# A change to a kernel

A Trainium2 kernel in Tile for eight cores. Each change is traced through the code before it is run; then its result is given, and at the end why.

## The inputs

From the reference program:

~~~python
kernel_name = 'mk_metaformer_d1_conv_nchw384_r4_7182b7'
~~~

The reference program's inputs, by name, type and shape, before any split over the cores:

~~~text
x: bfloat16 [32, 96, 56, 56]
L0_conv_Wf: bfloat16 [384, 96]
L0_conv_bf: bfloat16 [384]
L0_conv_Wv: bfloat16 [384, 96]
L0_conv_bv: bfloat16 [384]
L0_conv_Wp: bfloat16 [96, 384]
L0_conv_bp: bfloat16 [96]
L0_conv_sim_alpha: bfloat16 [1]
L0_conv_sim_beta: bfloat16 [1]
L0_ffn_W1: bfloat16 [384, 96]
L0_ffn_b1: bfloat16 [384]
L0_ffn_W2: bfloat16 [96, 384]
L0_ffn_b2: bfloat16 [96]
~~~

## The kernel

This version passes the check below.

~~~python
import ml_dtypes
import numpy as np
import concourse.bass as bass
import concourse.tile as tile
from concourse import mybir
from concourse.libnrt import PhysicalAddress, get_dma_mask_from_physical, logical_to_physical_core_id
BF = mybir.dt.bfloat16
F32 = mybir.dt.float32
F16 = mybir.dt.float16
I32 = mybir.dt.int32
I16 = mybir.dt.int16
AF = mybir.ActivationFunctionType
OP = mybir.AluOpType
X = mybir.AxisListType.X
NR = 8
NT = 1568
NQ = 784
TW = 112
GROUPS = list(range(8))
MAGIC = 0x5F3759DF
NTN = 8
B_AT = {6: [(0, 0.3)], 7: [(1, 0.3)], 8: [(2, 0.0), (3, 0.5)], 9: [(4, 0.0), (5, 0.5)], 10: [(6, 0.2), (7, 0.5)]}
C_AT = {8: [(0, 0.1)], 9: [(1, 0.1), (2, 0.4)], 10: [(3, 0.0), (4, 0.1), (5, 0.2)], 11: [(6, 0.0), (7, 0.5)]}
def input_shard_spec():
    return {"x": (None, None, "hbm", None)}
def _bf_table():
    cols = {}
    parts = []
    at = 0
    def put(name, arr):
        nonlocal at
        full = np.zeros((128, arr.shape[1]), np.float32)
        full[: arr.shape[0]] = arr
        cols[name] = (at, at + arr.shape[1])
        at += arr.shape[1]
        parts.append(full)
    put("ident", np.eye(128))
    pool = np.zeros((TW, 7, 16))
    for i in range(7):
        for k in range(TW):
            row, col = 4 * i + k // 28, k % 28
            pool[k, i, (row // 7) * 4 + col // 7] = 1.0
    put("pool", pool.reshape(TW, -1))
    head = np.zeros((128, 3, 8))
    for j in range(3):
        for p in range(128):
            head[p, j, (128 * j + p) // 48] = 1.0
    put("head", head.reshape(128, -1))
    sel = np.zeros((96, 255))
    sel[:, 127] = 1.0
    put("sel", sel)
    put("ones", np.ones((128, 128)))
    return np.concatenate(parts, 1).astype(ml_dtypes.bfloat16), cols
def _f32_table():
    ind1 = np.zeros((128, 76), np.float32)
    ind1[:76] = 1.0 / (76 * 96)
    ind2 = np.zeros((128, 96), np.float32)
    for o in range(95):
        for k in range(95):
            if o // 19 == k // 19:
                ind2[k, o] = 1.0 / (19 * 384)
    return np.concatenate([np.eye(128, dtype=np.float32), ind1, ind2, np.ones((128, 128), np.float32)], 1)
def _sel_table():
    t = np.zeros((8, NR, 2), np.float32)
    for p in range(8):
        for r in range(NR):
            img = 4 * r + p // 2
            g = img // 6
            lo = (4 * r) // 6
            if g < 5:
                t[p, r, g - lo] = 1.0
    return t.reshape(8, NR * 2)
def kernel(tc, ins, outs):
    nc = tc.nc
    out_d = outs[0]
    bft, bcol = _bf_table()
    cb_d = nc.inline_tensor(bft)
    cf_d = nc.inline_tensor(_f32_table())
    cs_d = nc.inline_tensor(_sel_table())
    one_d = nc.inline_tensor(np.ones((1, NT), ml_dtypes.bfloat16))
    scr = nc.dram_tensor("ln_scr", [2 * NR, 28, 56], BF, kind="Internal")
    recv = nc.dram_tensor("recv_buf", [NR, 8, 96, NT], BF, kind="Internal")
    pid_sp = nc.sync.partition_id()
    from contextlib import ExitStack
    with ExitStack() as es:
        es.enter_context(nc.allow_low_precision(reason="bf16 data"))
        es.enter_context(nc.allow_non_contiguous_dma(reason="small weights"))
        const = es.enter_context(tc.sbuf_pool(name="const", bufs=1))
        work = es.enter_context(tc.sbuf_pool(name="work", bufs=2))
        small = es.enter_context(tc.sbuf_pool(name="small", bufs=3))
        keep = es.enter_context(tc.sbuf_pool(name="keep", bufs=1))
        big = es.enter_context(tc.psum_pool(name="big", bufs=2))
        lps = es.enter_context(tc.psum_pool(name="lps", bufs=1))
        smp = es.enter_context(tc.psum_pool(name="smp", bufs=2))
        def bigt():
            return big.tile([128, 1024], F32, name="ps_big")
        def lt():
            return lps.tile([128, 1024], F32, name="ps_l")
        def trt():
            return smp.tile([128, 512], F32, name="ps_sm")[:].bitcast(BF)
        def smt():
            return smp.tile([128, 512], F32, name="ps_sm")
        cb = const.tile([128, bft.shape[1]], BF, name="cb")
        nc.sync.dma_start(out=cb[:], in_=cb_d[:, :])
        c = lambda n: cb[:, bcol[n][0]:bcol[n][1]]
        ident = c("ident")
        poolind = c("pool").rearrange("p (i m) -> p i m", m=16)
        headind = c("head").rearrange("p (j h) -> p j h", h=8)
        sel = c("sel")
        ones = c("ones")
        def load_x(r, after=None):
            xt = keep.tile([96, NT], BF, name=f"xt{r}")
            q = pid_sp // 2
            src = ins["x"][bass.ds(q + 4 * r, 1), :, :, :].rearrange("o c h w -> (o c) (h w)")
            if after is not None:
                nc.vector.tensor_copy(xt[0:1, 0:1], after[0:1, 0:1])
            nc.sync.dma_start(out=xt[:], in_=src)
            return xt
        xts = [None] * NR
        xts[0] = load_x(0)
        wf = const.tile([48, 8, 97], BF, name="wf")
        wv = const.tile([48, 8, 97], BF, name="wv")
        nc.sync.dma_start(out=wf[:, :, 0:96], in_=ins["L0_conv_Wf"][:, :].rearrange("(h p) c -> p h c", p=48))
        nc.scalar.dma_start(out=wf[:, :, 96], in_=ins["L0_conv_bf"][:].rearrange("(h p) -> p h", p=48))
        cf = const.tile([128, 128 + 76 + 96 + 128], F32, name="cf")
        nc.sync.dma_start(out=cf[:], in_=cf_d[:, :])
        identf, ind1, ind2, onesf = cf[:, 0:128], cf[:, 128:204], cf[:, 204:300], cf[:, 300:428]
        nc.sync.dma_start(out=wv[:, :, 0:96], in_=ins["L0_conv_Wv"][:, :].rearrange("(h p) c -> p h c", p=48))
        nc.scalar.dma_start(out=wv[:, :, 96], in_=ins["L0_conv_bv"][:].rearrange("(h p) -> p h", p=48))
        wp = const.tile([96, 384], BF, name="wp")
        nc.sync.dma_start(out=wp[:], in_=ins["L0_conv_Wp"][:, :])
        w1 = const.tile([76, 5, 96], BF, name="w1")
        nc.sync.dma_start(out=w1[:], in_=ins["L0_ffn_W1"][0:380, :].rearrange("(g p) c -> p g c", p=76))
        w2 = const.tile([96, 384], BF, name="w2")
        nc.sync.dma_start(out=w2[:], in_=ins["L0_ffn_W2"][:, :])
        W1T = const.tile([97, 384], BF, name="W1T")
        nc.scalar.dma_start(out=W1T[96:97, :], in_=ins["L0_ffn_b1"][:].unsqueeze(0))
        vec = const.tile([128, 4], BF, name="vec")
        nc.scalar.dma_start(out=vec[0:96, 0:1], in_=ins["L0_conv_bp"][:].unsqueeze(1))
        nc.scalar.dma_start(out=vec[0:96, 1:2], in_=ins["L0_ffn_b2"][:].unsqueeze(1))
        nc.scalar.dma_start(out=vec[:, 2:3], in_=ins["L0_conv_sim_alpha"][:].unsqueeze(0).to_broadcast([128, 1]))
        nc.scalar.dma_start(out=vec[:, 3:4], in_=ins["L0_conv_sim_beta"][:].unsqueeze(0).to_broadcast([128, 1]))
        selt = const.tile([128, NR * 2], F32, name="selt")
        nc.sync.dma_start(out=selt[:], in_=cs_d[bass.ds(pid_sp, 1), :].to_broadcast([128, NR * 2]))
        bp = const.tile([96, 1], F32, name="bp")
        nc.vector.tensor_copy(bp[:], vec[0:96, 0:1])
        b2 = const.tile([96, 1], F32, name="b2")
        nc.vector.tensor_copy(b2[:], vec[0:96, 1:2])
        alpha = const.tile([128, 1], F32, name="alpha")
        nc.vector.tensor_copy(alpha[:], vec[:, 2:3])
        hbeta = const.tile([128, 1], F32, name="hbeta")
        nc.vector.tensor_scalar(hbeta[:], vec[:, 3:4], 0.5, None, op0=OP.mult)
        NB = 2
        xnq = [const.tile([97, NT + 16], BF, name=f"xnq{i}") for i in range(NB)]
        xnT = [const.tile([112, 14 * 98 + 32], BF, name=f"xnT{i}") for i in range(NB)]
        sqb = [const.tile([128, 3, NT + 16], BF, name=f"sqb{i}") for i in range(1)]
        tnb = [const.tile([97, NT], BF, name=f"tnb{i}") for i in range(NTN)]
        bdb = [const.tile([97, 1032], BF, name=f"bdb{i}") for i in range(2)]
        pmb = [const.tile([128, 128], BF, name=f"pmb{i}") for i in range(2)]
        nc.gpsimd.memset(sqb[0][:, :, NT:], 0.0)
        for i in range(NB):
            nc.vector.memset(xnq[i][:, NT:], 0.0)
            nc.sync.dma_start(out=xnq[i][96:97, 0:NT], in_=one_d[:, :])
            nc.gpsimd.memset(xnT[i][:, 13 * 98:], 0.0)
            nc.gpsimd.memset(xnT[i][:, :].rearrange("p (a b) -> p a b", b=2)[:, 48:686:49, 1], 0.0)
        for i in range(2):
            nc.gpsimd.memset(bdb[i][:], 0.0)
            nc.gpsimd.memset(pmb[i][:, 96:], 0.0)
        for i in range(NTN):
            nc.sync.dma_start(out=tnb[i][96:97, :], in_=one_d[:, :])
        WfT = const.tile([97, 384], BF, name="WfT")
        Qm = const.tile([97, 8, 128], BF, name="Qm")
        MT = const.tile([97, 8, 97], BF, name="MT")
        W2T = const.tile([128, 3, 96], BF, name="W2T")
        def center(w, np_, ng, name):
            s = small.tile([np_, ng], F32, name=f"cs_{name}")
            nc.vector.tensor_reduce(s[:], w, axis=X, op=OP.add)
            nc.vector.tensor_scalar(s[:], s[:], -1.0 / 96, None, op0=OP.mult)
            nc.vector.tensor_tensor(w, w, s[:].unsqueeze(2).to_broadcast([np_, ng, 96]), op=OP.add)
        def prep_f():
            center(wf[:, :, 0:96], 48, 8, "wf")
            tr = trt()
            for h in range(8):
                nc.tensor.transpose(tr[0:97, h * 48:h * 48 + 48], wf[:, h, :], ident[0:48, 0:48])
            nc.scalar.copy(WfT[:], tr[0:97, 0:384])
            ps = bigt()
            for h in range(8):
                nc.tensor.matmul(ps[0:97, h * 128:h * 128 + 97], wf[:, h, :], wf[:, h, :], start=True, stop=True)
            nc.vector.memset(Qm[:, :, 97:], 0.0)
            nc.scalar.copy(Qm[:, :, 0:97], ps[0:97, :].rearrange("p (h c) -> p h c", h=8)[:, :, 0:97])
        def prep_v():
            center(wv[:, :, 0:96], 48, 8, "wv")
            tr = trt()
            for h in range(8):
                nc.tensor.transpose(tr[0:48, h * 96:h * 96 + 96], wp[:, h * 48:h * 48 + 48], ident[0:96, 0:96])
            wpT = const.tile([48, 8, 96], BF, name="wpT")
            nc.scalar.copy(wpT[:].rearrange("p h o -> p (h o)"), tr[0:48, 0:768])
            ps = bigt()
            for h in range(8):
                nc.tensor.matmul(ps[0:97, h * 128:h * 128 + 96], wv[:, h, :], wpT[:, h, :], start=True, stop=True)
            nc.gpsimd.memset(MT[:, :, 96:97], 0.0)
            nc.gpsimd.memset(MT[96:97, :, 96:97], 1.0)
            nc.scalar.copy(MT[:, :, 0:96], ps[0:97, :].rearrange("p (h c) -> p h c", h=8)[:, :, 0:96])
        def prep_ffn():
            rs1 = small.tile([76, 5], F32, name="rs1")
            nc.vector.tensor_reduce(rs1[:], w1[:], axis=X, op=OP.add)
            ps = smt()
            nc.tensor.matmul(ps[0:76, 0:5], ind1[0:76, :], rs1[:], start=True, stop=True)
            mn1 = small.tile([76, 5], F32, name="mn1")
            nc.vector.tensor_copy(mn1[:], ps[0:76, 0:5])
            z1 = work.tile([76, 5, 96], F32, name="z1", bufs=1)
            nc.vector.tensor_tensor(z1[:], w1[:], mn1[:].unsqueeze(2).to_broadcast([76, 5, 96]), op=OP.subtract)
            s1 = const.tile([76, 5, 96], BF, name="s1w")
            nc.scalar.activation(s1[:], z1[:], AF.Sign)
            center(s1[:], 76, 5, "w1")
            tr = trt()
            for g in range(5):
                nc.tensor.transpose(tr[0:96, g * 76:g * 76 + 76], s1[:, g, :], ident[0:76, 0:76])
            nc.scalar.copy(W1T[0:96, 0:380], tr[0:96, 0:380])
            nc.vector.memset(W1T[0:96, 380:384], 0.0)
            rs2 = small.tile([96, 1], F32, name="rs2")
            nc.vector.tensor_reduce(rs2[:], w2[:], axis=X, op=OP.add)
            ps = smt()
            nc.tensor.matmul(ps[0:96, 0:1], ind2[0:96, :], rs2[:], start=True, stop=True)
            mn2 = small.tile([96, 1], F32, name="mn2")
            nc.vector.tensor_scalar(mn2[:], ps[0:96, 0:1], -1.0, None, op0=OP.mult)
            s2 = const.tile([96, 384], BF, name="s2w")
            nc.scalar.activation(s2[:], w2[:], AF.Sign, bias=mn2[:])
            tr = trt()
            for j in range(3):
                nc.tensor.transpose(tr[:, j * 96:j * 96 + 96], s2[:, j * 128:j * 128 + 128], ident[0:96, 0:96])
            nc.scalar.copy(W2T[:].rearrange("p j o -> p (j o)"), tr[:, 0:288])
            nc.vector.memset(W2T[:, :, 95:96], 0.0)
        def rsqrt(v, shape, name, out=None):
            n = shape
            y = small.tile(n, F32, name=f"rq_y{name}")
            a = small.tile(n, F32, name=f"rq_a{name}")
            full = tuple(slice(None) for _ in n)
            vi, yi = v.bitcast(I32), y[full].bitcast(I32)
            nc.vector.tensor_scalar(yi, vi, 1, None, op0=OP.logical_shift_right)
            nc.vector.tensor_scalar(yi, yi, -1.0, float(MAGIC), op0=OP.mult, op1=OP.add)
            for it in range(2):
                nc.vector.tensor_tensor(a[full], y[full], y[full], op=OP.mult)
                nc.vector.scalar_tensor_tensor(a[full], a[full], -0.5, v, op0=OP.mult, op1=OP.mult)
                dst = y[full] if (it == 0 or out is None) else out
                nc.vector.scalar_tensor_tensor(dst, a[full], 1.5, y[full], op0=OP.add, op1=OP.mult)
            return y
        def ln_stats(srcs, slots, eps, eng, nm):
            n = 28 * len(srcs)
            sqs = []
            for src in srcs:
                sq = work.tile([96, NT], BF, name="lnsq")
                if eng is None:
                    nc.vector.tensor_tensor(sq[:, 0:1120], src[:, 0:1120], src[:, 0:1120], op=OP.mult)
                    nc.gpsimd.tensor_tensor(sq[:, 1120:], src[:, 1120:], src[:, 1120:], op=OP.mult)
                elif eng is nc.scalar:
                    nc.scalar.activation(sq[:], src, AF.Square)
                else:
                    eng.tensor_tensor(sq[:], src, src, op=OP.mult)
                sqs.append(sq[:])
            st = smt()
            for c0, group in ((56, sqs), (0, srcs)):
                for k, src in enumerate(group):
                    for j in range(28):
                        R = 28 * k + j
                        nc.tensor.matmul(st[:, c0:c0 + 56], sel[0:96, 127 - R:255 - R], src[:, j * 56:j * 56 + 56],
                                         start=R == 0, stop=R == n - 1)
            m2 = small.tile([n, 56], F32, name="m2")
            nc.scalar.activation(m2[:], st[0:n, 0:56], AF.Square, scale=1.0 / 96)
            v = small.tile([n, 56], F32, name="var")
            nc.vector.scalar_tensor_tensor(v[:], st[0:n, 56:112], 1.0 / 96, m2[:], op0=OP.mult, op1=OP.subtract)
            nc.vector.tensor_scalar(v[:], v[:], 0.0, eps, op0=OP.max, op1=OP.add)
            rb = small.tile([n, 56], BF, name="rbf")
            rsqrt(v[:], [n, 56], "ln", out=rb[:])
            for k, slot in enumerate(slots):
                nc.sync.dma_start(out=scr[slot, :, :], in_=rb[28 * k:28 * k + 28, :])
        def ln_load(slot, nm):
            bc = work.tile([96, NT], BF, name="lnbc" + nm, bufs=3 if nm == "a" else 2)
            nc.sync.dma_start(out=bc[:], in_=scr[slot, :, :].rearrange("a b -> (a b)").unsqueeze(0).to_broadcast([96, NT]))
            return bc
        def mm784(ps, M, lhsT, rhs, **kw):
            nc.tensor.matmul(ps[0:M, 0:512], lhsT, rhs[:, 0:512], **kw)
            nc.tensor.matmul(ps[0:M, 512:784], lhsT, rhs[:, 512:784], **kw)
        def local_max(pm, np_, name):
            m = small.tile([np_, 1], F32, name=f"lm_{name}")
            nc.vector.tensor_reduce(m[:], pm, axis=X, op=OP.max)
            ps = smt()
            nc.tensor.transpose(ps[0:1, 0:np_], m[:], identf[0:np_, 0:np_])
            o = keep.tile([1, 1], F32, name=f"lmo_{name}")
            nc.vector.tensor_reduce(o[:], ps[0:1, 0:np_], axis=X, op=OP.max)
            return o
        e1 = [keep.tile([1, 8, 1], F32, name=f"e1_{r}") for r in range(NR)]
        e2 = [keep.tile([1, 8, 1], F32, name=f"e2_{r}") for r in range(NR)]
        SG1 = keep.tile([128, 5], F32, name="SG1")
        SG2 = keep.tile([128, 5], F32, name="SG2")
        tts, y2s, hs = [None] * NR, [None] * NR, [None] * NR
        bc1, bc2, a1out, rns = [None] * NR, [None] * NR, [None] * NR, [None] * NR
        def stage_a0(rs, eng=nc.gpsimd):
            ln_stats([xts[r][:] for r in rs], [2 * r for r in rs], 1e-6, eng, "a")
        def stage_a1(r):
            xt = xts[r]
            bc = bc1[r]
            xq = xnq[r % NB]
            v = lambda a: a.rearrange("c (a q b) -> c q a b", q=2, b=28)
            for q in range(2):
                nc.vector.tensor_tensor(xq[0:96, q * NQ:(q + 1) * NQ].rearrange("c (a b) -> c a b", b=28),
                                        v(xt[:])[:, q], v(bc[:])[:, q], op=OP.mult)
            yield
            xT = xnT[r % NB]
            tr = bigt()[:].bitcast(BF)
            for i in range(14):
                o = (i // 7) * 1024 + (i % 7) * 98
                nc.tensor.transpose(tr[:, o:o + 97], xq[0:97, i * TW:i * TW + 128], ident[0:97, 0:97])
            nc.scalar.copy(xT[:, 0:14 * 98].rearrange("p (q i c) -> p q i c", q=2, c=98)[:, :, :, 0:97],
                           tr[0:112, :].rearrange("p (q f) -> p q f", q=2)[:, :, 0:686]
                           .rearrange("p q (i c) -> p q i c", c=98)[:, :, :, 0:97])
            yield
            ps = smt()
            for q in range(2):
                for i in range(7):
                    k = (7 * q + i) * 98
                    nc.tensor.matmul(ps[:, q * 16:q * 16 + 16], xT[:, k:k + 128], poolind[0:112, i, :],
                                     start=i == 0, stop=i == 6)
            xp = small.tile([97, 32], BF, name="xp")
            nc.scalar.activation(xp[:], ps[0:97, 0:32], AF.Copy, scale=1.0 / 49)
            yield
            ps = smt()
            for h in range(8):
                nc.tensor.matmul(ps[:, h * 32:h * 32 + 32], Qm[:, h, :], xp[:], start=True, stop=True)
            gs = small.tile([97, 8, 32], F32, name="gs")
            nc.scalar.copy(gs[:].rearrange("p h m -> p (h m)"), ps[0:97, 0:256])
            yield
            prod = small.tile([97, 32, 8], BF, name="prod")
            nc.vector.tensor_tensor(prod[:].rearrange("p m h -> p h m"), gs[:],
                                    xp[:].unsqueeze(1).to_broadcast([97, 8, 32]), op=OP.mult)
            ps = smt()
            for q in range(2):
                nc.tensor.matmul(ps[:, q:q + 1], prod[:, q * 16:q * 16 + 16, :].rearrange("p m h -> p (m h)"),
                                 ones[0:97, 0:1], start=True, stop=True)
            yield
            ssq = small.tile([128, 2], F32, name="ssq")
            nc.vector.tensor_scalar(ssq[:], ps[:, 0:2], 1e-24, None, op0=OP.max)
            rs = rsqrt(ssq[:], [128, 2], "g")
            yield
            D = small.tile([128, 2, 128], F32, name="D")
            for q in range(2):
                nc.vector.tensor_scalar(D[:, q, :], identf, rs[:, q:q + 1], alpha[:], op0=OP.mult, op1=OP.mult)
            ps = smt()
            nc.tensor.matmul(ps[:, 0:256], onesf, D[:].rearrange("p q k -> p (q k)"), start=True, stop=True)
            gt = small.tile([97, 32, 8], mybir.dt.float16, name="gt")
            nc.vector.tensor_tensor(gt[:], gs[:].rearrange("p h m -> p m h"),
                                    ps[0:97, 0:256].rearrange("p (m h) -> p m h", h=8), op=OP.mult)
            a1out[r] = (xp, gt)
            yield
        def stage_a1d(r):
            sq = sqb[0]
            xq = xnq[r % NB]
            for j in range(3):
                for s in range(2):
                    ps = bigt()
                    mm784(ps, 128, WfT[:, j * 128:(j + 1) * 128], xq[0:97, s * NQ:(s + 1) * NQ], start=True, stop=True)
                    nc.scalar.activation(sq[:, j, s * NQ:(s + 1) * NQ], ps[:, 0:784], AF.Square)
                    yield
            ps = smt()
            for i in range(14):
                for j in range(3):
                    nc.tensor.matmul(ps[:, i * 8:i * 8 + 8], sq[:, j, i * TW:i * TW + 128], headind[:, j, :],
                                     start=j == 0, stop=j == 2)
            nv = small.tile([112, 112], F32, name="nv")
            nc.vector.tensor_scalar(nv[:], ps[0:112, 0:112], 1e-24, None, op0=OP.max)
            rn = rsqrt(nv[:], [112, 112], "n")
            rns[r] = rn[:]
            yield
        def stage_a2(r):
            xp, gt = a1out[r]
            rn = rns[r]
            xq, xT, xt = xnq[r % NB], xnT[r % NB], xts[r]
            tt = tts[r] = xt
            mx = small.tile([112, 14, 8], F32, name="mx")
            mks = []
            for q in range(2):
                L = lt()
                for i in range(7):
                    k = (7 * q + i) * TW
                    nc.tensor.matmul(L[:, i * 128:i * 128 + 128], xq[0:97, k:k + 128],
                                     gt[:, q * 16:q * 16 + 16, :].rearrange("p m h -> p (m h)"), start=True, stop=True)
                Lv = L[0:112, 0:896].rearrange("p (i m h) -> p i m h", m=16, h=8)
                mq = mx[:, 7 * q:7 * q + 7, :]
                nc.vector.tensor_reduce(mq, Lv.rearrange("p i m h -> p i h m"), axis=X, op=OP.max)
                mk = work.tile([112, 7, 16, 8], BF, name="mk")
                nc.vector.tensor_tensor(mk[:], Lv, mq.unsqueeze(2).to_broadcast([112, 7, 16, 8]), op=OP.is_equal)
                mks.append(mk)
                yield
            co = small.tile([112, 112], F32, name="co")
            nc.vector.tensor_tensor(co[:], mx[:].rearrange("p i h -> p (i h)"), rn, op=OP.mult)
            th = small.tile([112, 112], F32, name="th")
            nc.scalar.activation(th[:], co[:], AF.Tanh, scale=0.5, bias=hbeta[0:112, :])
            sim = small.tile([112, 14, 8], BF, name="sim")
            nc.vector.tensor_scalar(sim[:].rearrange("p i h -> p (i h)"), th[:], 0.5, 0.5, op0=OP.mult, op1=OP.add)
            Ss = []
            for q in range(2):
                S = work.tile([112, 7, 16, 8], BF, name="S")
                nc.vector.tensor_tensor(
                    S[:], mks[q][:], sim[:, 7 * q:7 * q + 7, :].unsqueeze(2).to_broadcast([112, 7, 16, 8]), op=OP.mult)
                Ss.append(S[:].rearrange("p i m h -> p i (m h)"))
            yield
            v = lambda a: a.rearrange("c (a q b) -> c q a b", q=2, b=28)
            STs = []
            for q in range(2):
                Sf = Ss[q]
                ps = smt()
                for i in range(7):
                    k = (7 * q + i) * 98
                    nc.tensor.matmul(ps[:, 0:128], xT[:, k:k + 128], Sf[:, i, :], start=i == 0, stop=i == 6)
                bdv = bdb[q][:].rearrange("p (h k) -> p h k", k=129)[:, :, 0:128].rearrange("p h (m e) -> p h m e", e=8)[:, :, :, 0]
                nc.vector.tensor_tensor(bdv, ps[0:97, 0:128].rearrange("p (m h) -> p h m", h=8),
                                        xp[:, q * 16:q * 16 + 16].unsqueeze(1).to_broadcast([97, 8, 16]), op=OP.add)
                tr = lt()[:].bitcast(BF)
                for i in range(7):
                    nc.tensor.transpose(tr[:, i * TW:i * TW + TW], Sf[:, i, :], ident[0:112, 0:112])
                ST = work.tile([128, NQ], BF, name="ST")
                nc.scalar.copy(ST[:], tr[:, 0:NQ])
                STs.append(ST)
                yield
            for q in range(2):
                ST, bd = STs[q], bdb[q]
                ps = smt()
                for h in range(8):
                    nc.tensor.matmul(ps[:, 0:97], bd[:, h * 128:h * 128 + 128], MT[:, h, :], start=h == 0, stop=h == 7)
                ri = small.tile([128, 1], F32, name="ri")
                nc.vector.reciprocal(ri[:], ps[:, 96:97])
                pm = pmb[q]
                nc.scalar.activation(pm[:, 0:96], ps[:, 0:96], AF.Copy, scale=ri[:])
                ps = lt()
                xv = v(xt[:])[:, q]
                nc.tensor.matmul(ps[0:96, 0:512], pm[:, 0:96], ST[:, 0:512], start=True, stop=False)
                nc.tensor.matmul(ps[0:96, 0:504], ident[0:96, 0:96], xv[:, 0:18], start=False, stop=False)
                nc.tensor.matmul(ps[0:96, 504:512], ident[0:96, 0:96], xv[:, 18, 0:8], start=False, stop=True)
                nc.tensor.matmul(ps[0:96, 512:784], pm[:, 0:96], ST[:, 512:784], start=True, stop=False)
                nc.tensor.matmul(ps[0:96, 512:532], ident[0:96, 0:96], xv[:, 18, 8:28], start=False, stop=False)
                nc.tensor.matmul(ps[0:96, 532:784], ident[0:96, 0:96], xv[:, 19:28], start=False, stop=True)
                nc.scalar.activation(xv, ps[0:96, 0:784].rearrange("c (a b) -> c a b", b=28), AF.Identity, bias=bp[:])
                yield
        def stage_l2(r):
            ln_stats([tts[r][:]], [2 * r + 1], 1e-5, None, "b")
            bc2[r] = ln_load(2 * r + 1, "b")
        def stage_a3(r, cc):
            tt = tts[r]
            bc = bc2[r]
            tn = tnb[r % NTN]
            nc.gpsimd.tensor_tensor(tn[0:96, :], tt[:], bc[:], op=OP.mult)
            yield
            pm = small.tile([128, 6], F32, name="pm1")
            for s in range(2):
                for j in range(3):
                    ps = bigt()
                    mm784(ps, 128, W1T[:, j * 128:(j + 1) * 128], tn[:, s * NQ:(s + 1) * NQ], start=True, stop=True)
                    nc.vector.tensor_reduce(pm[:, 2 * j + s:2 * j + s + 1], ps[:, 0:784], axis=X, op=OP.max,
                                            apply_absolute_value=True)
                    yield
            o = local_max(pm[:], 128, f"a{r}")
            inc = cc.remote_dma_broadcast_einops(e1[r][:], o[:], remote_sem=cc.sems[r], repeat="R p f -> S p R f")
            cc.wait_inc(cc.sems[r], inc, acquire=[e1[r][:]])
            yield
        def group_scale(g, e, SG, name):
            pieces = []
            lo, hi = 12 * g, 12 * g + 12
            for r in range(NR):
                a, b = max(lo, 8 * r), min(hi, 8 * r + 8)
                if a < b:
                    pieces.append((r, a - 8 * r, b - 8 * r))
            t = small.tile([1, 4], F32, name=f"gm_{name}")
            for k, (r, a, b) in enumerate(pieces):
                nc.vector.tensor_reduce(t[:, k:k + 1], e[r][:, a:b, 0], axis=X, op=OP.max)
            gm = small.tile([1, 4], F32, name=f"gs_{name}")
            nc.vector.tensor_reduce(gm[:, 0:1], t[:, 0:len(pieces)], axis=X, op=OP.max)
            nc.vector.tensor_scalar(gm[:, 1:2], gm[:, 0:1], 1e-5, None, op0=OP.add)
            nc.vector.tensor_scalar(gm[:, 2:3], gm[:, 0:1], 1e-30, None, op0=OP.max)
            rc = small.tile([1, 2], F32, name=f"gr_{name}")
            nc.vector.reciprocal(rc[:], gm[:, 1:3])
            nc.vector.tensor_scalar(rc[:, 1:2], rc[:, 1:2], 128.0 - 1e-5, None, op0=OP.mult)
            sc = small.tile([1, 1], F32, name=f"gc_{name}")
            nc.vector.scalar_tensor_tensor(sc[:], rc[:, 0:1], 128.0, rc[:, 1:2], op0=OP.mult, op1=OP.min)
            ps = smt()
            nc.tensor.matmul(ps[:, 0:1], onesf[0:1, :], sc[:], start=True, stop=True)
            nc.vector.tensor_copy(SG[:, g:g + 1], ps[:, 0:1])
        def round_scale(r, SG, name):
            lo, hi = (4 * r) // 6, (4 * r + 3) // 6
            if lo == hi:
                return SG[:, lo:lo + 1]
            t = small.tile([128, 1], F32, name=f"rsc_{name}")
            nc.vector.tensor_scalar(t[:], SG[:, lo:lo + 1], selt[:, 2 * r:2 * r + 1], None, op0=OP.mult)
            if hi < 5:
                nc.vector.scalar_tensor_tensor(t[:], SG[:, hi:hi + 1], selt[:, 2 * r + 1:2 * r + 2], t[:],
                                               op0=OP.mult, op1=OP.add)
            return t[:]
        def stage_b(r, cc):
            s1 = round_scale(r, SG1, "b")
            tn = tnb[r % NTN]
            y2 = keep.tile([96, NT], BF, name=f"y2_{r}")
            y2s[r] = y2
            pm = small.tile([96, 2], F32, name="pm2")
            for s in range(2):
                hq = work.tile([128, 3, NQ], BF, name="hq")
                for j in range(3):
                    ps = bigt()
                    mm784(ps, 128, W1T[:, j * 128:(j + 1) * 128], tn[:, s * NQ:(s + 1) * NQ], start=True, stop=True)
                    nc.scalar.activation(hq[:, j, :], ps[:, 0:784], AF.Gelu, scale=s1)
                    yield
                ps = bigt()
                for j in range(3):
                    mm784(ps, 96, W2T[:, j, :], hq[:, j, :], start=j == 0, stop=j == 2)
                if r < 4:
                    nc.scalar.activation(y2[:, s * NQ:(s + 1) * NQ], ps[0:96, 0:784], AF.Identity, bias=b2[:])
                else:
                    nc.vector.tensor_scalar(y2[:, s * NQ:(s + 1) * NQ], ps[0:96, 0:784], b2[:], None, op0=OP.add)
                nc.vector.tensor_reduce(pm[:, s:s + 1], y2[:, s * NQ:(s + 1) * NQ], axis=X, op=OP.max,
                                        apply_absolute_value=True)
                yield
            o = local_max(pm[:], 96, f"b{r}")
            sem = cc.sems[NR + r]
            inc = cc.remote_dma_broadcast_einops(e2[r][:], o[:], remote_sem=sem, repeat="R p f -> S p R f")
            cc.wait_inc(sem, inc, acquire=[e2[r][:]])
            yield
        def stage_c(r, cc):
            s2 = round_scale(r, SG2, "c")
            ot = y2s[r]
            nc.vector.tensor_scalar(ot[:], y2s[r][:], s2[0:96], None, op0=OP.mult)
            (nc.gpsimd if r < 5 else nc.vector).tensor_tensor(ot[:], ot[:], tts[r][:], op=OP.add)
            sem = cc.sems[2 * NR + r]
            for arm in tc.SwitchCoreId([mybir.EngineType.Pool], n=128):
                rank = arm.logical % 8
                pa0 = None
                me = arm.pa
                root = PhysicalAddress.from_phys(logical_to_physical_core_id(arm.logical - rank), node_id=arm.node_id_4)
                if rank:
                    mask = get_dma_mask_from_physical(me.phys, root.phys)
                    cc.remote_dma(recv[r, rank, :, :], ot[:], remote_sem=sem, pid=root.pnc, routing_id=root.rid,
                                  dma_engine_mask=mask)
                else:
                    tot = 0
                    for k in range(1, 8):
                        ph = logical_to_physical_core_id(arm.logical + k)
                        tot += bin(get_dma_mask_from_physical(ph, me.phys)).count("1")
                    cc.wait_inc(sem, tot, acquire=[recv[r, :, :, :]])
            dst = out_d[4 * r, :, 0:28, :].rearrange("c h w -> c (h w)")
            nc.sync.dma_start(out=dst, in_=ot[:], cond=pid_sp == 0)
            for k in range(1, 8):
                img, half = 4 * r + k // 2, k % 2
                dst = out_d[img, :, 28 * half:28 * half + 28, :].rearrange("c h w -> c (h w)")
                nc.sync.dma_start(out=dst, in_=recv[r, k, :, :], cond=pid_sp == 0)
        with tc.collective(replica_groups=[GROUPS], sems=3 * NR,
                           shared_outs=[*[e[:] for e in e1], *[e[:] for e in e2], recv[:, :, :, :]]) as cc:
            def weave(gens):
                live = [[g[0], 0, g[1], g[2] if len(g) > 2 else 0.0] for g in gens]
                while live:
                    live.sort(key=lambda t: t[3] + (1 - t[3]) * t[1] / t[2])
                    t = live[0]
                    try:
                        next(t[0])
                        t[1] += 1
                    except StopIteration:
                        live.remove(t)
            def chain(*gs):
                for g in gs:
                    yield from g()
            scaled = set()
            def later_b(b):
                for g in sorted({(4 * b) // 6, min((4 * b + 3) // 6, 4)}):
                    if ("1", g) not in scaled:
                        scaled.add(("1", g))
                        group_scale(g, e1, SG1, "1")
                yield
                yield from stage_b(b, cc)
            def later_c(b):
                for g in sorted({(4 * b) // 6, min((4 * b + 3) // 6, 4)}):
                    if ("2", g) not in scaled:
                        scaled.add(("2", g))
                        group_scale(g, e2, SG2, "2")
                stage_c(b, cc)
                yield
            def sched(t):
                gens, dense = [], []
                if 0 <= t - 1 < NR:
                    gens.append((stage_a2(t - 1), 7))
                if 0 <= t < NR:
                    gens.append((stage_a1(t), 7))
                weave(gens)
                if 3 <= t + 1 < NR:
                    bc1[t + 1] = ln_load(2 * t + 2, "a")
                if 0 <= t - 1 < NR:
                    stage_l2(t - 1)
                if 0 <= t < NR:
                    dense.append((stage_a1d(t), 7))
                if 0 <= t - 2 < NR:
                    dense.append((stage_a3(t - 2, cc), 9, 0.6))
                for r, at in B_AT.get(t, []):
                    dense.append((later_b(r), 11, at))
                for r, at in C_AT.get(t, []):
                    dense.append((later_c(r), 1, at))
                weave(dense)
            stage_a0([0], nc.vector)
            bc1[0] = ln_load(0, "a")
            prep_f()
            for r in range(1, 4):
                xts[r] = load_x(r)
            stage_a0([1], nc.scalar)
            stage_a0([2, 3], nc.scalar)
            for r in range(1, 3):
                bc1[r] = ln_load(2 * r, "a")
            prep_v()
            for r in range(4, NR):
                xts[r] = load_x(r, bc1[0])
            for t in range(12):
                sched(t)
                if t == 0:
                    prep_ffn()
                if t == 1:
                    stage_a0([4, 5])
                if t == 2:
                    stage_a0([6, 7])
~~~

## The check

Each version is built for the chip and then run in the instruction-level simulator with its race detector on. The run must end, and the outputs must be finite and agree with the reference within bounds. A version can fail by a data race, a semaphore race, a deadlock, NaN or inf, wrong values, a read of memory that it has not written, or a refusal by the build. The simulator fills memory that was never written with NaN and refuses most reads of bytes that still belong to an earlier tile. Tile gives a tile its slot at its first write; tiles of one tag take their slots in the order in which the code first writes them, while other ready work may be reordered; a deadlock over slots is found when the kernel is built. The race detector takes semaphore waits and drains, with what follows from them, as order. Queue order serves between TensorE's matmuls and transposes, except in the row-tile case below; on another engine it does not order a compute instruction's write after an earlier compute instruction's read, whatever the distance. It also counts as data races, when nothing orders them, two engines on one PSUM bank and 32-partition quadrant, reads included; two matmuls from different row tiles of one tiling mode into one bank and quadrant; and two Pool instructions in which different Q7 cores both read or both write the same 16 partitions, the cores being counted from each operand's start partition. A wait on an engine's compute instruction covers its earlier compute instructions. Most reads of SBUF or PSUM bytes last written under another tensor's name are refused, padding included.

## Change 1, to the kernel above

~~~diff
--- before.py
+++ after.py
@@ -19,8 +19,9 @@
 GROUPS = list(range(8))
 MAGIC = 0x5F3759DF
 NTN = 8
-B_AT = {6: [(0, 0.3)], 7: [(1, 0.3)], 8: [(2, 0.0), (3, 0.5)], 9: [(4, 0.0), (5, 0.5)], 10: [(6, 0.2), (7, 0.5)]}
-C_AT = {8: [(0, 0.1)], 9: [(1, 0.1), (2, 0.4)], 10: [(3, 0.0), (4, 0.1), (5, 0.2)], 11: [(6, 0.0), (7, 0.5)]}
+B_AT = {6: [(0, 0.5)], 7: [(1, 0.5)], 8: [(2, 0.3)], 9: [(3, 0.0), (4, 0.3), (5, 0.6)], 10: [(6, 0.0), (7, 0.4)]}
+C_AT = {8: [(0, 0.1)], 9: [(1, 0.1), (2, 0.3)], 10: [(3, 0.1), (4, 0.3), (5, 0.5)], 11: [(6, 0.0), (7, 0.5)]}
+PEB = 7
 def input_shard_spec():
     return {"x": (None, None, "hbm", None)}
 def _bf_table():
@@ -78,6 +79,10 @@
     cf_d = nc.inline_tensor(_f32_table())
     cs_d = nc.inline_tensor(_sel_table())
     one_d = nc.inline_tensor(np.ones((1, NT), ml_dtypes.bfloat16))
+    rs_np = np.zeros((28, 28, 96), np.float32)
+    for j in range(28):
+        rs_np[j, j] = 1.0
+    rs_d = nc.inline_tensor(rs_np.reshape(28, -1).astype(ml_dtypes.bfloat16))
     scr = nc.dram_tensor("ln_scr", [2 * NR, 28, 56], BF, kind="Internal")
     recv = nc.dram_tensor("recv_buf", [NR, 8, 96, NT], BF, kind="Internal")
     pid_sp = nc.sync.partition_id()
@@ -150,6 +155,8 @@
         nc.vector.tensor_copy(alpha[:], vec[:, 2:3])
         hbeta = const.tile([128, 1], F32, name="hbeta")
         nc.vector.tensor_scalar(hbeta[:], vec[:, 3:4], 0.5, None, op0=OP.mult)
+        rowsel = const.tile([28, 28, 96], BF, name="rowsel")
+        nc.sync.dma_start(out=rowsel[:].rearrange("p a b -> p (a b)"), in_=rs_d[:, :])
         NB = 2
         xnq = [const.tile([97, NT + 16], BF, name=f"xnq{i}") for i in range(NB)]
         xnT = [const.tile([112, 14 * 98 + 32], BF, name=f"xnT{i}") for i in range(NB)]
@@ -272,6 +279,8 @@
             nc.vector.tensor_scalar(v[:], v[:], 0.0, eps, op0=OP.max, op1=OP.add)
             rb = small.tile([n, 56], BF, name="rbf")
             rsqrt(v[:], [n, 56], "ln", out=rb[:])
+            if not slots:
+                return rb
             for k, slot in enumerate(slots):
                 nc.sync.dma_start(out=scr[slot, :, :], in_=rb[28 * k:28 * k + 28, :])
         def ln_load(slot, nm):
@@ -442,13 +451,26 @@
                 nc.scalar.activation(xv, ps[0:96, 0:784].rearrange("c (a b) -> c a b", b=28), AF.Identity, bias=bp[:])
                 yield
         def stage_l2(r):
+            if r >= PEB:
+                rb = ln_stats([tts[r][:]], [], 1e-5, nc.vector, "b")
+                tn = tnb[r % NTN]
+                for s in range(2):
+                    ps = bigt()
+                    for j in range(14):
+                        o = 56 * j if j < 9 else 512 + 56 * (j - 9)
+                        nc.tensor.matmul(ps[0:96, o:o + 56], rowsel[:, 14 * s + j, :], rb[:], start=True, stop=True)
+                    for lo, hi, o in ((0, 504, 0), (504, 784, 512)):
+                        nc.vector.tensor_tensor(tn[0:96, s * NQ + lo:s * NQ + hi], tts[r][:, s * NQ + lo:s * NQ + hi],
+                                                ps[0:96, o:o + hi - lo], op=OP.mult)
+                return
             ln_stats([tts[r][:]], [2 * r + 1], 1e-5, None, "b")
             bc2[r] = ln_load(2 * r + 1, "b")
         def stage_a3(r, cc):
             tt = tts[r]
             bc = bc2[r]
             tn = tnb[r % NTN]
-            nc.gpsimd.tensor_tensor(tn[0:96, :], tt[:], bc[:], op=OP.mult)
+            if r < PEB:
+                nc.gpsimd.tensor_tensor(tn[0:96, :], tt[:], bc[:], op=OP.mult)
             yield
             pm = small.tile([128, 6], F32, name="pm1")
             for s in range(2):
@@ -528,28 +550,30 @@
             nc.vector.tensor_scalar(ot[:], y2s[r][:], s2[0:96], None, op0=OP.mult)
             (nc.gpsimd if r < 5 else nc.vector).tensor_tensor(ot[:], ot[:], tts[r][:], op=OP.add)
             sem = cc.sems[2 * NR + r]
+            gather(r, cc, ot, sem, [k for k in range(1, 8) if r < NR - 1 or k < 4])
+            dst = out_d[4 * r, :, 0:28, :].rearrange("c h w -> c (h w)")
+            nc.sync.dma_start(out=dst, in_=ot[:], cond=pid_sp == 0)
+        def gather(r, cc, src, sem, ranks):
+            lo, hi = ranks[0], ranks[-1] + 1
             for arm in tc.SwitchCoreId([mybir.EngineType.Pool], n=128):
                 rank = arm.logical % 8
-                pa0 = None
                 me = arm.pa
                 root = PhysicalAddress.from_phys(logical_to_physical_core_id(arm.logical - rank), node_id=arm.node_id_4)
-                if rank:
+                if rank in ranks:
                     mask = get_dma_mask_from_physical(me.phys, root.phys)
-                    cc.remote_dma(recv[r, rank, :, :], ot[:], remote_sem=sem, pid=root.pnc, routing_id=root.rid,
+                    cc.remote_dma(recv[r, rank, :, :], src[:], remote_sem=sem, pid=root.pnc, routing_id=root.rid,
                                   dma_engine_mask=mask)
-                else:
+                elif rank == 0:
                     tot = 0
-                    for k in range(1, 8):
+                    for k in ranks:
                         ph = logical_to_physical_core_id(arm.logical + k)
                         tot += bin(get_dma_mask_from_physical(ph, me.phys)).count("1")
-                    cc.wait_inc(sem, tot, acquire=[recv[r, :, :, :]])
-            dst = out_d[4 * r, :, 0:28, :].rearrange("c h w -> c (h w)")
-            nc.sync.dma_start(out=dst, in_=ot[:], cond=pid_sp == 0)
-            for k in range(1, 8):
+                    cc.wait_inc(sem, tot, acquire=[recv[r, lo:hi, :, :]])
+            for k in ranks:
                 img, half = 4 * r + k // 2, k % 2
                 dst = out_d[img, :, 28 * half:28 * half + 28, :].rearrange("c h w -> c (h w)")
                 nc.sync.dma_start(out=dst, in_=recv[r, k, :, :], cond=pid_sp == 0)
-        with tc.collective(replica_groups=[GROUPS], sems=3 * NR,
+        with tc.collective(replica_groups=[GROUPS], sems=3 * NR + 1,
                            shared_outs=[*[e[:] for e in e1], *[e[:] for e in e2], recv[:, :, :, :]]) as cc:
             def weave(gens):
                 live = [[g[0], 0, g[1], g[2] if len(g) > 2 else 0.0] for g in gens]
@@ -588,17 +612,22 @@
                 weave(gens)
                 if 3 <= t + 1 < NR:
                     bc1[t + 1] = ln_load(2 * t + 2, "a")
-                if 0 <= t - 1 < NR:
+                if 0 <= t - 1 < NR - 1:
                     stage_l2(t - 1)
                 if 0 <= t < NR:
                     dense.append((stage_a1d(t), 7))
-                if 0 <= t - 2 < NR:
-                    dense.append((stage_a3(t - 2, cc), 9, 0.6))
+                if 0 <= t - 2 < NR - 1:
+                    dense.append((stage_a3(t - 2, cc), 9, 0.6 if t < NR else 0.0))
                 for r, at in B_AT.get(t, []):
                     dense.append((later_b(r), 11, at))
                 for r, at in C_AT.get(t, []):
                     dense.append((later_c(r), 1, at))
                 weave(dense)
+                if t == NR:
+                    stage_l2(t - 1)
+                    for _ in stage_a3(t - 1, cc):
+                        pass
+                    gather(NR - 1, cc, tts[NR - 1], cc.sems[3 * NR], [4, 5, 6, 7])
             stage_a0([0], nc.vector)
             bc1[0] = ln_load(0, "a")
             prep_f()
~~~

### Trace

1. The diff, hunk by hunk.
 - `B_AT` and `C_AT`: the trips or offsets at which `later_b` and `later_c` are woven change. Trip 9 now holds `(3, 0.0), (4, 0.3), (5, 0.6)`. `PEB = 7` is new. Tags concerned are `hq` (work, 2 slots), `ps_big` (2 slots) and `ps_sm`.
 - `rs_np`, `rs_d`, `rowsel`: a constant of shape [28, 28, 96] in BF, loaded by one sync DMA.
 - `ln_stats`: with empty `slots` it returns `rb` without a store to `scr`.
 - `stage_l2` for r = 7: the broadcast of `rb` goes through TensorE into `bigt()`, and VectorE multiplies into `tnb[7]`. `stage_a3` skips its Pool multiply for r = 7.
 - `stage_c` and `gather`: the sending code moves into a function with a rank list. Round 7 is split into ranks 1-3 and ranks 4-7. `sems` grows to 25.
 - `sched`: `stage_l2(7)`, `stage_a3(7)` and an early gather of `tts[7]` are placed after the weave of t = 8.

2. Data order in the new tables. `group_scale` for group g reads the `e` columns 12g to 12g+11. `later_b(3)` needs group 2 (rounds 3, 4); `later_b(4)` needs groups 2 and 3 (rounds 3, 4, 5); `later_b(6)` needs group 4 (rounds 6, 7). `stage_a3(r)` is written at t = r + 2 for r up to 6, and at the end of t = 8 for r = 7. Trip 9 and trip 10 therefore come after their sources. For C, `later_c(1)` at t = 9 needs `e2[2]` (b at t = 8), `later_c(3)` at t = 10 needs `e2[3]` and `e2[4]` (t = 9), and `later_c(6)` at t = 11 needs `e2[6]` and `e2[7]` (t = 10). All are written earlier.

3. Slots under the new trip 9. Could three `stage_b` generators live at once exceed the two `hq` slots? The weave key is `t[3] + (1 - t[3]) * t[1] / t[2]` with t[2] = 11. Step 1 of a generator is the group scale. Steps 2, 3, 4 are j = 0, 1, 2 of s = 0: each takes a `bigt()`, fills it by matmul and writes `hq[:, j, :]` by Gelu. Step 5 takes a `bigt()` for the `W2T` product, which is the last read of that `hq`. Steps 6 to 9 repeat this for s = 1.
 - b3 has keys n/11: s0 j0 .091, s0 W2 .364, s1 j0 .455, j1 .545, j2 .636, W2 .727.
 - b4 has keys .3 + .0636n: s0 j0 .364, s0 W2 .555, s1 j0 .618, j1 .682, j2 .745, W2 .809.
 - b5 has keys .6 + .0364n: start .600, s0 j0 .636, j1 .673, j2 .709, W2 .745.

4. `hq` tiles in order of first write: b3s0 (.091), b4s0 (.364), b3s1 (.455), b4s1 (.618), b5s0 (.636). b3s0 is finished at .364 and b4s0 at .555, so b3s1 and b4s1 each find a slot. At b5s0 the two slots belong to b3s1, whose last read is at .727, and b4s1, whose last read is at .809. Neither has been released in the code so far. So the first Gelu of b5 must wait for work that is written later. That alone need not be fatal, because other ready work may pass it.

5. Can that later work pass? It needs `ps_big` slots. The `ps_big` tiles from .618 on, in code order, are: b4 s1 j0, then b3 s1 j2 and b5 j0 (a tie at .636), then b5 j1 (.673), b4 s1 j1 (.682), b5 j2 (.709), b3 s1 W2 (.727). Tiles of one tag are first written in code order.
 - b4 s1 j0 and b3 s1 j2 are read by Gelu into `hq` tiles that hold slots, so they release.
 - b5 j0 is filled by its matmuls, which need only `W1T` and `tnb[5]`. Its reader is the Gelu into b5s0, which has no `hq` slot. This `ps_big` slot stays held.
 - b5 j1 takes the second `ps_big` slot, and its Gelu writes the same unplaced `hq`. It stays held too.
 - b4 s1 j1 is the next `ps_big` tile and has no slot. b3 s1 W2 stands behind it.

6. The cycle: b5's Gelu waits for the release of b3s1 or b4s1; b3s1 waits for the b3 W2 matmuls, and b4s1 for b4 j1, j2 and W2; each of those waits for a `ps_big` slot; both slots wait for b5's Gelus. Either order of the tie at .636 leaves the same set, since b3 j2 comes before b5 j1 both ways. The other pools offer no way out: `bigt` is always `big` with `bufs=2`, and `hq` takes the default `bufs=2` of `work`.

7. Comparison with the old table: at t = 8 and t = 9 two generators at 0.0 and 0.5 are woven, and each holds one live `hq` at a time because s1 begins only after the s0 W2. Two slots suffice there. Trip 10 of the new table, `(6, 0.0), (7, 0.4)`, also has two. Only trip 9 has three.

8. The `rowsel` path. `rs_np[j, j] = 1.0` sets 96 entries, so `rowsel[:, 14*s+j, :]` of shape [28, 96] copies row 14s+j of `rb` to 96 partitions. Columns 0-503 lie in the first bank and 512-791 in the second; no matmul crosses a bank. Each `start=True` clears bits and not data, as the Trainium skill says on its PSUM page, and the column ranges are disjoint. The VectorE multiply has one PSUM input, reads 0:504 and 512:792, all written. `tnb[7]` row 96 is filled by the DMA at setup. This closes. `rowsel` adds 5376 bytes per partition; a sum of the pools is about 194,300 bytes, against about 208 KiB usable on the Trainium skill's SBUF page.

9. The early gather. Ranks 4-7 of round 7 hold images 30 and 31, whose `img // 6` is 5, so `_sel_table` leaves both factors 0 and the final value is `tts[7]` itself. Sending `tts[7]` is therefore right in value. `cc.sems[24]` exists with 25 semaphores and is separate from index 23 used by ranks 1-3. The acquire slices 4:8 and 1:4 match the later reads. `tts[7]` is not written after `stage_a2(7)`. This closes. `bc2[7]` is `None` but is not used for r = 7.

10. Weighing: values, banks, space and semaphores of the new code close. The table for trip 9 weaves three `stage_b` generators over two `hq` slots and two `ps_big` slots, and the cycle of step 6 does not depend on timing. The forecast is a deadlock over slots, found when the kernel is built.

Verdict before the run: it deadlocks (chance of passing: 5 in 100).

### Result

The version deadlocked.

~~~text
concourse.bass_interp.DeadlockException: Deadlock detected!
Tile hq_4741 (needed by I-4745, InstActivation from kernel.py::530) is waiting for a slot of tag 'hq' (without tag= or offset=, a tile's tag is its name) of pool 'work' (bufs=2); all of that tag's slots are held by hq_4712, hq_4734.
Tile ps_big_4754 (needed by I-4755, InstMatmult from kernel.py::291) is waiting for a slot of tag 'ps_big' (without tag= or offset=, a tile's tag is its name) of pool 'big' (bufs=2); all of that tag's slots are held by ps_big_4742, ps_big_4750.
If the tiles on a line above must be live at the same time, raise bufs= for their tag or give some of them another tag.
Core 0, ins I-4756, InstMatmult from kernel.py::292 deadlocked waiting for instruction I-4755, InstMatmult from kernel.py::291 to start in instruction I-4756
Core 0, ins I-4757, InstActivation from kernel.py::530 deadlocked waiting for instruction I-4756, InstMatmult from kernel.py::292 to complete in instruction I-4757
Core 0, ins I-4757, InstActivation from kernel.py::530 deadlocked waiting for instruction I-4755, InstMatmult from kernel.py::291 to complete in instruction I-4757
Core 0, ins I-4759, InstMatmult from kernel.py::291 deadlocked waiting for instruction I-4755, InstMatmult from kernel.py::291 to start in instruction I-4759
Core 0, ins I-4760, InstMatmult from kernel.py::292 deadlocked waiting for instruction I-4755, InstMatmult from kernel.py::291 to start in instruction I-4760
Core 0, ins I-4761, InstActivation from kernel.py::530 deadlocked waiting for instruction I-4760, InstMatmult from kernel.py::292 to complete in instruction I-4761
Core 0, ins I-4761, InstActivation from kernel.py::530 deadlocked waiting for instruction I-4759, InstMatmult from kernel.py::291 to complete in instruction I-4761
Core 0, ins I-4763, InstMatmult from kernel.py::291 deadlocked waiting for instruction I-4759, InstMa
~~~

## Trying a fix

Steps 4 to 6 found this. hq_4741 is b5's first hq, whose Gelu is I-4745; hq_4712 and hq_4734 are b3s1 and b4s1. ps_big_4754 is b4's s1 j1, kept out by ps_big_4742 and ps_big_4750, b5's j0 and j1. Three woven generators need three hq slots.

~~~diff
--- before.py
+++ after.py
@@ -524,5 +524,5 @@
             pm = small.tile([96, 2], F32, name="pm2")
             for s in range(2):
-                hq = work.tile([128, 3, NQ], BF, name="hq")
+                hq = work.tile([128, 3, NQ], BF, name="hq", bufs=3)
                 for j in range(3):
                     ps = bigt()
~~~

Each generator holds one hq at a time, so three slots serve b3, b4 and b5; every Gelu can then run and free its ps_big. The tag pm2 has three slots already. The extra hq costs 4704 bytes per partition, about 199,000 in all, under the usable 208 KiB. What remains is a fault that the build's deadlock hid, in the rowsel path or in the split gather with its arms that do nothing; step 8 and step 9 close on both. Chance of passing: 82 in 100.

The patched version passed the check.

The run confirms that a third `hq` slot breaks the cycle with the new `B_AT` and the three-way weave intact; the patched version was not run on a chip. The patch cures the fault. It gives up no part of the change and costs 4704 bytes per partition. The space total is a hand sum: the run shows that the tiles fit, not the figure. The `rowsel` path and the split gather passed with the rest and were not tested alone.

## Why change 1 failed

The deciding rule comes from the statement of the check: tiles of one tag are first written in code order, so a product that would free an `hq` cannot overtake an earlier `ps_big` tile that has no slot. Before the change, `B_AT` put at most two `stage_b` generators into one trip, and each holds one live `hq` at a time, so two slots were enough.

On a chip. The build stops while the instructions are being ordered, so no program exists and nothing reaches a chip.

The trace in hindsight. The forecast of the trace was right, by the true cause, and steps 3 to 6 decided it. Step 5 left the tie at .636 open. The id spacing (4742, 4750, 4754) fits b5's j = 0 being written just before b3's j = 2, and step 6 had covered both orders.

Steps 8 and 9 named no second fault. The `rowsel` path and the split gather stand unchanged in the patched version, which passed, and that settles their doubts as far as the check goes. Step 8's space sum was not printed by any run, though the patched version builds with one more `hq` on top of it.

To carry over. When a schedule table weaves more generators in one trip, list each pool tag's tiles by first write and last read in woven order. If more are live than `bufs`, check whether the work that frees a slot itself waits for the stalled generator: for its data, or for a slot, of the same tag or of another, that the stalled generator holds or must take first.
